# A change to a kernel

A Trainium2 kernel in raw Bass. Each change is traced through the code before it is run; then its result is given, and at the end why.

## The inputs

From the reference program:

~~~python
kernel_name = 'mk_adaln_d2_jaxref_r8_f45a03'
~~~

The reference program's inputs, by name, type and shape:

~~~text
L0_attn_data: float32 [1, 2048, 512]
L0_attn_mask: int32 [512, 512]
L0_attn_weight: float32 [512, 512]
L0_attn_bias: float32 [512]
L0_ffn_gate_w: float32 [1376, 512]
L0_ffn_up_w: float32 [1376, 512]
L0_ffn_down_w: float32 [512, 1376]
L0_ffn_gate_a: float32 [16, 512]
L0_ffn_gate_b: float32 [1376, 16]
L0_ffn_up_a: float32 [16, 512]
L0_ffn_up_b: float32 [1376, 16]
L0_ffn_down_a: float32 [16, 1376]
L0_ffn_down_b: float32 [512, 16]
L0_c: float32 [1, 512]
L0_wmod: float32 [512, 3072]
L1_attn_W_in: float32 [2048, 512]
L1_attn_conv_w: float32 [1024, 4]
L1_attn_conv_b: float32 [1024]
L1_attn_W_x: float32 [64, 1024]
L1_attn_W_dt: float32 [1024, 32]
L1_attn_b_dt: float32 [1024]
L1_attn_A_log: float32 [1024, 16]
L1_attn_D: float32 [1024]
L1_attn_W_out: float32 [512, 1024]
L1_ffn_base_W: float32 [512, 512]
L1_ffn_router_W: float32 [8, 512]
L1_ffn_lora_A: float32 [8, 512, 16]
L1_ffn_lora_B: float32 [8, 16, 512]
L1_c: float32 [1, 512]
L1_wmod: float32 [512, 3072]
~~~

## The kernel

This version passes the check below. Parts that the changes do not touch are left out, as marked.

~~~python
from contextlib import ExitStack
from concourse import mybir
F32 = mybir.dt.float32
F16 = mybir.dt.float16
I32 = mybir.dt.int32
U32 = mybir.dt.uint32
ALU = mybir.AluOpType
ACT = mybir.ActivationFunctionType
X = mybir.AxisListType.X
P = 128
T = 2048
D = 512
KD = D // P
HID = 1376
# ... lines 15 to 18 left out
CH = 256
# ... lines 20 to 22 left out
KI = DI // P
NS = 16
RDT = 32
TAPS = 4
NE = 8
ER = NE * LORA
RA = NE + ER
WS = 64.0
LS = WS ** 0.5
DG = 4
NDG = KI // DG
AHEAD = 4
STEPS = NDG * NS
LN_EPS = 1e-5
RMS_EPS = 1e-6
GB_AT = {0: (4, 5), 2: (6, 7)}
YB_AT = {0: (4,), 2: (6,)}
T3_AT = {3: (0,), 4: (1,)}
WO_AT = {1: (2,), 3: (3,), 4: (4,), 5: (5,), 6: (6,), 7: (7,)}
WO_NEXT = {30: (0,), 31: (1,)}
WO_LAST = {19: (0, 0), 20: (0, 1), 21: (1, 0), 23: (1, 1)}
XT_AT = {6 + m: (m,) for m in range(KI)}
T4_AT = {12: (0,), 14: (1,)}
YA_AT = {16: (0,), 17: (2,)}
RA_AT = 18
WX_AT = 17
GA_AT = {18: (0,), 19: (1,), 20: (2,), 21: (3,)}
TSB_AT = 22
DT_AT = {23: (0, 1), 24: (2, 3), 25: (4, 5), 26: (6, 7)}
MID_AT = 26
BASE_AT = {22: (0,), 27: (1,), 28: (2,), 29: (3,)}
# ... lines 54 to 59 stand in the diff
    return k * per + (j + 1)
def build(nc, A, out):
    with ExitStack() as ctx:
        def sb(name, shape, dt=F32, c=ctx):
            return c.enter_context(nc.sbuf_tensor(name, shape, dt))
        def ps(name, shape, c):
            return c.enter_context(nc.psum_tensor(name, shape, F32))
        def sems(names, c=ctx):
            return {n: c.enter_context(nc.semaphore(n)) for n in names.split()}
        x2_dram = nc.dram_tensor("x2_scratch", (T, D), F32, kind="Internal").ap()
        bt_dram = nc.dram_tensor("bt_scratch", (NCH, 1, (NS + C_TO) * CH), F32, kind="Internal").ap()
        wi_h = sb("wi_h", [P, KD, 2 * DI], F16)
        wi_l = sb("wi_l", [P, KD, 2 * DI], F16)
        wo = sb("wo", [P, KI, D])
        ba_h = sb("ba_h", [P, KD, D], F16)
        ba_l = sb("ba_l", [P, KD, D], F16)
        lb = sb("lb", [P, D])
        wx = sb("wx", [P, KI, RDT + 2 * NS])
        ra_h = sb("ra_h", [P, KD, RA], F16)
        ra_l = sb("ra_l", [P, KD, RA], F16)
        ident = sb("ident", [P, P])
        mhalf = sb("mhalf", [P, 8])
        epsilon = sb("epsilon", [P, TT])
        ones = sb("ones", [P, CH], F16)
        b_in = sb("b_in", [P, KI])
        silu_c = sb("silu_c", [P, 2, KD])
        h_h = sb("h_h", [P, KD, CH], F16)
        h_l = sb("h_l", [P, KD, CH], F16)
        x2 = sb("x2", [P, TT, D])
        taps = sb("taps", [P, KI, TAPS + 1])
# ... lines 90 to 119 left out
def products(pe, out, left, right, first=True, last=True):
# ... lines 121 to 126 left out
def layer_0(nc, A, x2_dram, W, c, sb, ps, sems):
# ... lines 128 to 137 left out
    RING = 3
    sil = sb("sil", [P, RING, CH], F32, c)
    hT = sb("hT", [P, TT, KD, P], F32, c)
    hid = sb("hid", [P, RING, CH], F32, c)
# ... lines 142 to 169 left out
    S = sems("x_loaded xb_done stats_done aggr_done veps_done rstd_done norm_done hT_done t_mm t_hi t_lo "
             "lin_mm o_used x1_done x1r_done gu_mm sil_done hid_done hid_hi hid_lo down_mm x2_done "
             "wm_loaded wm_used st_loaded st_pre st_hi st_used prep_step prep_sum prep_mm prep_read "
             "cvec_loaded act_begun dve_begun wmod_0 wmod_1 wmod_2 wmod_used mod_done stage_0 stage_1 stage_2 stage_3 stage_4 stage_5 "
             "stage_pre stage_hi stage_lo stage_lo_p lora_loaded lora_hi lora_split lora_mm d_loaded "
             "mask_mm bias_loaded", c)
# ... lines 176 to 192 left out
    SLOT = (0, 1, 2, 3, 4, 5, 0, 1, 2, 3, 0, 1, 2, 3)
# ... lines 194 to 219 left out
    def _(sp):
        def mod_0(i):
            if i in (2, 3):
                sp.wait_ge(S["wmod_used"], i - 1)
            elif i == 5:
# ... lines 225 to 342 left out
    def _(pe):
        pe.wait_ge(W["const_loaded"], 32)
        def turn(e):
            for t in range(TT):
# ... lines 347 to 350 left out
                elif e:
# ... lines 352 to 355 left out
        def modulation(i):
# ... lines 357 to 359 left out
            elif i in (3, 4):
                pe.wait_ge(S["mod_done"], i)
            elif i == 5:
# ... lines 363 to 373 left out
        def lora(n):
# ... lines 375 to 378 left out
            elif n == G1:
# ... lines 380 to 481 left out
    def _(act):
# ... lines 483 to 498 left out
        def silu(k, m):
# ... lines 500 to 502 left out
            nc.scalar.activation(sil[0:rows, m % RING], ps_gu[0:rows, m % 4, 0], ACT.Silu, scale=1.0 / WS)\
              .then_inc(S["sil_done"], 1)
        def hidden_high(k, m):
# ... lines 506 to 509 left out
            nc.scalar.activation(hid_h[0:rows, m], hid[0:rows, m % RING], ACT.Copy).then_inc(S["hid_hi"], 1)
# ... lines 511 to 573 left out
    def _(pool):
# ... lines 575 to 598 left out
        def hidden_low(k, m):
            rows = hid_rows(m)
            pool.wait_ge(S["hid_hi"], value(k, KH, m))
            nc.gpsimd.tensor_tensor(hid_l[0:rows, m], hid[0:rows, m % RING], hid_h[0:rows, m], ALU.subtract)\
# ... lines 603 to 630 left out
    def _(dve):
# ... lines 632 to 651 left out
        def hidden(k, m):
# ... lines 653 to 655 left out
            nc.vector.scalar_tensor_tensor(hid[0:rows, m % RING], ps_gu[0:rows, m % 4, 1], 1.0 / WS,
                                           sil[0:rows, m % RING], ALU.mult, ALU.mult).then_inc(S["hid_done"], 1)
# ... lines 658 to 838 left out
        def add_lora(n):
            dve.wait_ge(stage_in[SLOT[n]], slot_use(n))
            dve.wait_ge(S["lora_mm"], n if n == G0 else n - 1)
            st = early[SLOT[n]][:, 0:HID]
            nc.vector.scalar_tensor_tensor(st, st, WS, ps_lora[:, 0:HID], ALU.mult, ALU.add).then_inc(S["stage_pre"], 1)
# ... lines 844 to 847 left out
        def add_down_lora(q):
            tiles, piece, rows, _, st = pair(q)
# ... lines 850 to 852 left out
            nc.vector.scalar_tensor_tensor(st, st, WS, ps_o[0:rows, 0:len(tiles)].rearrange("p t n -> p (t n)"), ALU.mult, ALU.add)\
# ... lines 854 to 908 left out
                    add_down_lora(m - 1)
                if k == 0 and m == 2:
                    adaln_0(5)
                if m == 0:
                    dve.wait_ge(S["x_loaded"], (k + 1) * 16 + 16)
                    statistics(k * 2 + 2, xa)
                if m == 1:
                    if not last:
                        dve.wait_ge(S["xb_done"], k + 2)
                    normalise(k * 2 + 2, xa)
                if m == T1_AFTER:
                    low(k * 2 + 2, h1_h, h1_l, ps_t if last else hT)
                if m == LIN_AFTER and not last:
                    add_linear(k + 1, False)
                    statistics(k * 2 + 3, x1)
                if m == LIN_AFTER + 1 and not last:
                    normalise(k * 2 + 3, x1)
                prep(k, m)
            add_swiglu(k, 0, last)
            if not last:
                low(k * 2 + 3, h2_h, h2_l, hT)
            add_swiglu(k, 1, last)
def layer_1(nc, A, x2_dram, bt_dram, out, W, c, sb, ps, sems):
    xa = sb("xn", [P, TT, D], F32, c)
    x3, h3_h, h3_l = W["x2"], W["h_h"], W["h_l"]
    taps, d_vec, b_dt, expert = W["taps"], W["d_vec"], W["b_dt"], W["expert"]
    a_neg = sb("a_neg", [P, KI, NS], F32, c)
    diag_t = sb("diag_t", [P, KI, TAPS, P], F32, c)
    w_dt = sb("w_dt", [P, DI], F32, c)
    hist = sb("hist", [P, KI, TAPS - 1], F32, c)
# ... lines 939 to 945 stand in the diff
    c_cur = sb("c_cur", [P, TT, NS], F32, c)
    msq = sb("msq", [P, TT, 3], F32, c)
    mse = sb("mse", [P, TT, 3], F32, c)
    rms = sb("rms", [P, TT, 3], F32, c)
    tsb = sb("tsb", [P, CH], F32, c)
    ss_t = sb("ss_t", [RDT + 2 * NS, CH], F32, c)
    b_all = sb("b_all", [P, NS, CH], F32, c)
    c_all = sb("c_all", [P, KC, CH], F32, c)
# ... lines 954 to 960 stand in the diff
    carry = sb("carry", [P, STEPS, DG], F32, c)
    decay0 = sb("decay0", [P, KI // 2, NS], F32, c)
    fold = sb("fold", [P, STEPS, DG // 2], F32, c)
    acc = sb("acc", [P, TT, DI], F32, c)
    y = sb("y", [P, KI, CH], F32, c)
    stats = sb("stats1", [P, TT, 6], F32, c)
    mv = sb("mv1", [P, TT, 2], F32, c)
    veps = sb("veps1", [P, TT], F32, c)
    rstd = sb("rstd1", [P, TT], F32, c)
    nm = sb("nm", [P, TT], F32, c)
    nmr = sb("nmr", [P, TT], F32, c)
    rl = sb("rl", [P, TT, RA], F32, c)
    top = sb("top", [P, TT, 8], F32, c)
    top_at = sb("top_at", [P, TT, 8], U32, c)
    at = sb("at", [P, TT, 2], F32, c)
    gap = sb("gap", [P, TT], F32, c)
    e2 = sb("e2", [P, TT], F32, c)
    e2p = sb("e2p", [P, TT], F32, c)
    w12 = sb("w12", [P, TT, 2], F32, c)
    wd = sb("wd", [P, 2, TT, NE], F32, c)
    mid = sb("mid", [P, TT, ER], F32, c)
    mid_t = sb("mid_t", [P, TT, P], F32, c)
    ps_a = ps("ps_a", [P, DG, CH], c)
    ps_h = ps("ps_h", [P, TT, D], c)
    ps_m = ps("ps_m", [P, 2, D], c)
    ps_s = ps("ps_s", [P, D], c)
    ps_o = ps("ps_o1", [P, D], c)
    S = sems("w1_loaded begun diag_done diag_more aexp_done aneg_done "
             "xa_loaded x3_loaded stats_a aggr_a veps_a rstd_a nm_a nmr_a norm_a "
             "stats_b aggr_b veps_b rstd_b nm_b nmr_b norm_b "
             "t3_mm t3_hi t3_lo gate_mm gate_th gate_sg x_mm xw_done conv_pe tanh_done u_done wx_mm ss_in ss_mm pad_done "
             "sq_done ms_done me_done rms_done ssn_done tsb_mm tsb_done bt_stored b_0 b_1 b_2 b_3 "
             "du_done dt_mm dt_abs dt_exp dt_ln dt_done dtu_done c_done "
             "exp_half db_mul dbu_done decay0_done fold_done scan_half carry_done hT_done hT_used init_done hc_done hc_used c_in "
# ... lines 995 to 1003 left out
    def on_pool(s):
        return C_FROM <= s % NS < C_TO
    def use_of_step(s):
        return (s // NS) * (NS - KC + 1) + s % NS - (KC - 1 if s % NS >= C_TO else 0)
    def use_of_join(g):
        return g * (NS - KC + 1) + C_FROM
    def on_pool_before(i, s):
        return i * (NDG * KC) + (s // NS) * KC + s % NS - C_FROM
    def half_at(i, s, half):
        return (i * STEPS + s) * 2 + (half + 1)
# ... lines 1014 to 1018 left out
        if first and m in (2, 3):
# ... lines 1020 to 1028 left out
    def _(sp):
# ... lines 1030 to 1034 left out
        def spread_b(n, first):
            sp.wait_ge(S["tsb_done"], n + 1)
            sp.dma_start(bt_dram[n].rearrange("a (s t) -> (a s) t", s=NS + C_TO), tsb[RDT:RDT + NS + C_TO, :]).then_inc(S["bt_stored"], 16)
            sp.wait_ge(S["bt_stored"], n * 16 + 16)
            for q in range(4):
                if not first:
                    sp.wait_ge(S["dbu_done"], (n - 1) * STEPS + (NS + BQ * q + BQ))
# ... lines 1042 to 1044 left out
                if q == 0:
                    if not first:
                        sp.wait_ge(S["hc_done"], n * (NDG * KC))
                    sp.dma_start(c_all[:], bt_dram[n][:, (NS + C_FROM) * CH:].to_broadcast([P, KC * CH])
# ... lines 1049 to 1083 left out
    def _(pe):
# ... lines 1085 to 1118 left out
        def gate_tile(n, m, first=False):
# ... lines 1120 to 1122 left out
            elif m == 0:
                pe.wait_ge(S["u_done"], n * KI + (KI - 1))
            elif m == 1:
                pe.wait_ge(S["ss_in"], n + 1)
            elif m in (4, 5):
# ... lines 1128 to 1134 left out
        def dt_tile(n, m, first=False):
# ... lines 1136 to 1139 left out
            elif m % 2 == 0:
# ... lines 1141 to 1155 left out
        def turn_tsb(n):
            take_s(S["tsb_done"], n + 1)
            pe.sem_inc(W["met_pe"], 1)
            for t in range(TT):
                tr = pe.transpose(ps_s[0:RDT + NS + C_TO, t * P:(t + 1) * P], ssn[:, t, 0:RDT + NS + C_TO], W["ident"][:])
            tr.then_inc(S["tsb_mm"], 1)
        def convolve(n, m, first=False):
            pe.wait_ge(S["xw_done"], n * (3 * KI) + (3 * m + 3))
            if first:
                pe.wait_ge(*((S["diag_done"], (m + 1) * TAPS) if m < DG else (S["diag_more"], (m - DG + 1) * TAPS)))
# ... lines 1166 to 1172 left out
        def init_acc(i, g):
            pe.wait_ge(S["du_done"], i * NDG + (g + 1))
            for t in range(TT):
                for j in range(DG):
                    tr = pe.matmul(ps_h[:, t, j * P:(j + 1) * P], ab[:, g * DG + j, t * P:(t + 1) * P], W["ident"][:], is_transpose=True,
                                   start=False, stop=False, skip_group_check=True)
            tr.then_inc(S["init_done"], 1)
        def add_h(i, s):
            begin, last = s % NS == C_FROM, s % NS == C_TO - 1
            pe.wait_ge(S["hc_done"], on_pool_before(i, s) + 1)
            for t in range(TT):
                if begin:
                    bank_free(i, use_of_join(s // NS), t, False)
                for j in range(DG):
                    tr = pe.matmul(ps_h[:, t, j * P:(j + 1) * P], h[:, s % RING, j, t * P:(t + 1) * P], W["ident"][:],
                                   is_transpose=True, start=(begin and j == 0), stop=last, skip_group_check=True)
                if last:
                    tr.then_inc(S["hT_done"], 1)
            if not last:
                tr.then_inc(S["hc_used"], 1)
        def turn_h(i, s, first):
            pe.wait_ge(S["scan_half"], half_at(i, s, 1))
            for t in range(TT):
                bank_free(i, use_of_step(s), t, first)
                for j in range(DG):
                    tr = pe.transpose(ps_h[:, t, j * P:(j + 1) * P], h[:, s % RING, j, t * P:(t + 1) * P], W["ident"][:])
                tr.then_inc(S["hT_done"], 1)
        def turn_y(i, m):
            take_s(S["y_done"], value(i, KI // 2, m // 2))
            if m % DG == 0:
                pe.wait_ge(S["hT_used"], turned_at(i, use_of_step(NS - 1 if m == 0 else STEPS - 1), TT - 1))
# ... lines 1204 to 1207 left out
        def out_projection(p, q, first=False):
# ... lines 1209 to 1245 left out
                        pe.wait_ge(S["out_done"], p * TT)
                tok = slice(t * P, (t + 1) * P)
                products(pe, ps_o[:, t * RA:(t + 1) * RA], [(h4_h[:, k, tok], h4_l[:, k, tok]) for k in range(KD)],
                         [(W["ra_h"][:, k], W["ra_l"][:, k]) for k in range(KD)], True, False)
                mm = pe.matmul(ps_o[:, t * RA:(t + 1) * RA], W["ones"][0:2, 0:P], W["rb"], start=False, stop=True)
            mm.then_inc(S["ra_mm"], 1)
        def turn_mid(p):
            take_s(S["mid_in"], p + 1)
            pe.wait_ge(S["mid_done"], p + 1)
            for t in range(TT):
                tr = pe.transpose(ps_s[:, t * P:(t + 1) * P], mid[:, t, :], W["ident"][:])
            tr.then_inc(S["mid_mm"], 1)
        def experts(p, q):
            t, part = q // 2, q % 2
            tok = slice(t * P, (t + 1) * P)
            left = [(h4_h[:, k, tok], h4_l[:, k, tok]) for k in range(KD)]
            right = [(W["ba_h"][:, k], W["ba_l"][:, k]) for k in range(KD)]
            if part == 0:
                if t == 0:
                    pe.wait_ge(S["rl_done"], p + 1)
                else:
                    pe.wait_ge(S["out_done"], p * TT + 1)
                products(pe, ps_o[:], left[:2], right[:2], True, False)
                return
            products(pe, ps_o[:], left[2:], right[2:], False, False)
            pe.matmul(ps_o[:], W["ones"][64:66, 0:P], W["bb"], start=False, stop=False)
            pe.wait_ge(S["mid_in"], p + 1)
            pe.matmul(ps_o[:], mid_t[:, t], W["lb"][:], start=False, stop=True).then_inc(S["base_mm"], 1)
        def iteration(i, p, n, first, second):
            for s in range(STEPS):
# ... lines 1276 to 1284 stand in the diff
                        turn_y(p, m)
                for m in GB_AT.get(s, ()):
                    gate_tile(i, m)
                if n is not None:
                    for t in T3_AT.get(s, ()):
                        turn_in_a(n, t)
                    for m in at_slot(XT_AT, s, 2):
                        convolve(n, m)
                if p is not None:
                    for q in WO_AT.get(s, ()):
                        out_projection(p, q)
                for m in YA_AT.get(s, ()):
                    turn_y(i, m)
                if n is not None and s == WX_AT:
                    wx(n)
                if n is not None and s == WX_AT + 1:
                    turn_ss(n)
                if p is not None:
                    for t in T4_AT.get(s, ()):
                        turn_in_b(p, t)
                if n is not None and s == TSB_AT:
                    turn_tsb(n)
                if n is not None:
                    for m in GA_AT.get(s, ()):
                        gate_tile(n, m)
                if p is not None and s == RA_AT:
                    pe.wait_ge(S["t4_lo"], p * TT + TT)
                    router(p)
                if n is not None:
                    for m in DT_AT.get(s, ()):
                        dt_tile(n, m)
                if n is not None:
                    for m in XT_AT.get(s, ()):
                        x_tile(n, m, False)
                if p is not None and s == MID_AT:
                    turn_mid(p)
                if p is not None:
                    for q in BASE_AT.get(s, ()):
                        experts(p, q)
                if n is not None:
                    for q in WO_NEXT.get(s, ()):
                        out_projection(i, q, first)
                elif s in WO_LAST:
# ... lines 1328 to 1336 stand in the diff
                convolve(0, m - 2, True)
            x_tile(0, m, True)
            if m == 2:
                convolve(0, 0, True)
        convolve(0, KI - 2, True)
        convolve(0, KI - 1, True)
        wx(0)
        turn_ss(0)
        gate_tile(0, 0, True)
        gate_tile(0, 1, True)
        turn_tsb(0)
        pe.wait_ge(S["w1_loaded"], 16 * 2)
        for m in range(KI):
            dt_tile(0, m, True)
        gate_tile(0, 2, True)
        gate_tile(0, 3, True)
        iteration(0, None, 1, True, False)
        iteration(1, 0, 2, False, True)
        with pe.Fori(2, LASTC) as i:
            last_s[0] = (S["mid_in"], i - 1)
            iteration(i, i - 1, i + 1, False, False)
        last_s[0] = (S["mid_in"], LASTC - 1)
        iteration(LASTC, LASTC - 1, None, False, False)
        for m in range(DG, KI, 2):
            turn_y(LASTC, m)
        for part, t in ((2, 0), (2, 1), (3, 0), (3, 1)):
            out_projection_last(part, t)
        for t in range(TT):
            turn_in(LASTC, t, ps_h[:, t], S["t4_mm"], S["norm_b"])
        router(LASTC, True)
        experts_last()
    @block.scalar
    def _(act):
        def exps(i, s, first):
            g, st = s // NS, s % NS
            if st == 0:
                act.wait_ge(S["dt_done"], i * 2 + (g + 1))
            for half in range(2):
                if not (first and s == 0):
                    act.wait_ge(S["scan_half"], i * (2 * STEPS) + (2 * s + half - 1))
                if half:
                    if s:
                        keep_state(i, s - 1)
                    elif not first:
                        keep_state(i - 1, STEPS - 1)
                for j in (2 * half, 2 * half + 1):
                    m = g * DG + j
                    ex = nc.scalar.activation(ps_a[:, j, j % 2:], dt[:, m, j % 2:], ACT.Exp, scale=a_neg[:, m, st:st + 1])
                ex.then_inc(S["exp_half"], 1)
        def first_decay(n, g):
            act.wait_ge(S["dt_done"], n * 2 + (g + 1))
            for m in (g * DG + 1, g * DG + 3):
                op = nc.scalar.activation(decay0[:, m // 2, :], a_neg[:, m, :], ACT.Exp, scale=dt[:, m, 0:1])
            op.then_inc(S["decay0_done"], 1)
        def keep_state(i, s):
            act.wait_ge(S["scan_half"], half_at(i, s, 1))
            nc.scalar.activation(carry[:, s, :], h[:, s % RING, :, CH - 1], ACT.Copy).then_inc(S["carry_done"], 1)
# ... lines 1394 to 1420 left out
        def gate_tanh(i, m, first=False):
# ... lines 1422 to 1427 left out
        def dt_abs(n, m, first=False):
# ... lines 1429 to 1431 left out
            if not first and m == DG:
                act.wait_ge(S["init_done"], n * NDG)
                act.wait_ge(S["dt_done"], n * 2)
            top = dt[:, m] if m < DG else relu[:, m - DG]
            nc.scalar.activation(top, dt_bank(m), ACT.Relu, bias=b_dt[:, m:m + 1])
            nc.scalar.activation(ab[:, m], dt_bank(m), ACT.Abs, bias=b_dt[:, m:m + 1]).then_inc(S["dt_abs"], 1)
        def dt_decay(n, g):
            grp = slice(g * DG, (g + 1) * DG)
            act.wait_ge(S["dt_abs"], n * KI + (g + 1) * DG)
            nc.scalar.activation(ab[:, grp], ab[:, grp], ACT.Exp, scale=-1.0).then_inc(S["dt_exp"], 1)
        def dt_log(n, g):
            grp = slice(g * DG, (g + 1) * DG)
            act.wait_ge(S["dt_exp"], n * 2 + (g + 1))
            nc.scalar.activation(ab[:, grp], ab[:, grp], ACT.Ln, bias=1.0).then_inc(S["dt_ln"], 1)
        def d_u(n, g):
            act.wait_ge(S["dt_done"], n * 2 + (g + 1))
            for j in range(DG):
                m = g * DG + j
# ... lines 1450 to 1459 left out
        def tsb_in(n):
            act.wait_ge(S["tsb_mm"], n + 1)
            nc.scalar.activation(tsb[0:RDT + NS + C_TO, :], ps_s[0:RDT + NS + C_TO, 0:CH], ACT.Copy).then_inc(S["tsb_done"], 1)
# ... lines 1463 to 1539 left out
        def iteration(i, p, n, first):
            for s in range(STEPS):
# ... lines 1542 to 1544 left out
            others(i, p, n, first, STEPS - 1)
# ... lines 1546 to 1559 left out
        for m in range(DG):
            dt_abs(0, m, True)
        dt_decay(0, 0)
        dt_log(0, 0)
        for m in range(DG, KI):
            dt_abs(0, m, True)
        act.wait_ge(S["aneg_done"], 1)
        act.wait_ge(S["begun"], 3)
        first_decay(0, 0)
        iteration(0, None, 1, True)
        iteration(1, 0, 2, False)
        with act.Fori(2, LASTC) as i:
            iteration(i, i - 1, i + 1, False)
        iteration(LASTC, LASTC - 1, None, False)
        for t in range(TT):
            act.wait_ge(S["nmr_b"], NCH + t)
            nc.scalar.activation(xa[:, t], x3[:, t], ACT.Identity, scale=rstd[:, t:t + 1], bias=nmr[:, t:t + 1])\
              .then_inc(S["norm_b"], 1)
        for t in range(TT):
            high(LASTC, t, S["t4_mm"], S["t4_hi"], h4_h, ps_h[:, t])
        router_in(LASTC)
        router_exp(LASTC)
        mid_in(LASTC)
    @block.gpsimd
    def _(pool):
        def db(i, s, first):
            g, st = s // NS, s % NS
            if st % BQ == 0 and g == 0:
                pool.wait_ge(b_in[st // BQ], i * 16 + 16)
            if st == 0:
# ... lines 1590 to 1596 stand in the diff
            nc.gpsimd.tensor_tensor(head, head, fold[:, s, :], ALU.add).then_inc(S["dbu_done"], 1)
        def fold_carry(n, g, first=False):
            pool.wait_ge(S["decay0_done"], n * 2 + (g + 1))
            if not first:
                pool.wait_ge(S["carry_done"], n * STEPS if g else (n - 1) * STEPS + NS)
            steps = slice(g * NS, (g + 1) * NS)
            nc.gpsimd.tensor_tensor(fold[:, steps, :], decay0[:, g * 2:g * 2 + 2, :].rearrange("p a n -> p n a"),
                                    carry[:, steps, :].rearrange("p n (a b) -> p n a b", b=2)[:, :, :, 1], ALU.mult)\
              .then_inc(S["fold_done"], 1)
            pool.wait_ge(S["fold_done"], n * 2 + (g + 1))
        def weigh_h(i, s):
            if s == C_FROM:
                pool.wait_ge(S["c_in"], i * 16 + 16)
            pool.wait_ge(S["carry_done"], i * STEPS + s + 1)
            nc.gpsimd.tensor_tensor(h[:, s % RING], h[:, s % RING], c_all[:, s % NS - C_FROM, :].unsqueeze(1).to_broadcast([P, DG, CH]),
                                    ALU.mult).then_inc(S["hc_done"], 1)
        def inv_std_last(t):
            one = slice(t, t + 1)
            pool.wait_ge(S["aggr_b"], LASTC * TT + (t + 1))
            nc.gpsimd.tensor_tensor(veps[:, one], mv[:, t, 1:2], W["epsilon"][:, one], ALU.add).then_inc(S["veps_b"], 1)
            pool.wait_ge(S["veps_b"], NCH + t)
            nc.gpsimd.tensor_tensor(rstd[:, one], veps[:, one], W["mhalf"][:, one], ALU.pow).then_inc(S["rstd_b"], 1)
            pool.wait_ge(S["rstd_b"], NCH + t)
            nc.gpsimd.tensor_tensor(nm[:, one], mv[:, t, 0:1], rstd[:, one], ALU.mult).then_inc(S["nm_b"], 1)
            pool.wait_ge(S["nm_b"], NCH + t)
            nc.gpsimd.tensor_tensor(nmr[:, one], nm[:, one], W["mhalf"][:, 3 * TT:3 * TT + 1], ALU.mult).then_inc(S["nmr_b"], 1)
        def inv_std(n, aggr, ve, rs, nm_done, nmr_done):
            pool.wait_ge(aggr, n * TT + TT)
            nc.gpsimd.tensor_tensor(veps[:], mv[:, :, 1], W["epsilon"][:], ALU.add).then_inc(ve, 1)
            pool.wait_ge(ve, n + 1)
# ... lines 1627 to 1642 left out
        def dt_add(n, g, first=False):
            pool.wait_ge(S["dt_ln"], n * 2 + (g + 1))
            if g and not first:
                pool.wait_ge(S["exp_half"], n * (2 * STEPS))
            grp = slice(g * DG, (g + 1) * DG)
            nc.gpsimd.tensor_tensor(dt[:, grp], relu[:] if g else dt[:, grp], ab[:, grp], ALU.add).then_inc(S["dt_done"], 1)
        def gap_of(p):
            pool.wait_ge(S["top_at_done"], p * TT + TT)
            nc.gpsimd.tensor_tensor(gap[:], top[:, :, 1], top[:, :, 0], ALU.subtract).then_inc(S["gap_done"], 1)
            nc.gpsimd.tensor_copy(at[:], top_at[:, :, 0:2]).then_inc(S["at_done"], 1)
        def weigh(p, last=False):
            pool.wait_ge(S["e2_done"], p + 1)
            pool.sem_inc(W["met_pool"], 1)
            nc.gpsimd.tensor_scalar(e2p[:], e2[:], 1.0, None, ALU.add).then_inc(S["weigh_step"], 1)
            pool.wait_ge(S["weigh_step"], p * 8 + 1)
            nc.gpsimd.tensor_tensor(w12[:, :, 0], e2p[:], W["mhalf"][:, 3 * TT:3 * TT + TT], ALU.pow).then_inc(S["weigh_step"], 1)
            pool.wait_ge(S["weigh_step"], p * 8 + 2)
            nc.gpsimd.tensor_tensor(w12[:, :, 1], w12[:, :, 0], e2[:], ALU.mult).then_inc(S["weigh_step"], 1)
            if last:
                return
            pool.wait_ge(S["weigh_step"], p * 8 + 3)
            pool.wait_ge(S["at_done"], p + 1)
            pool.sem_inc(W["met_pool"], 1)
            for t in range(TT):
                for b in range(2):
                    nc.gpsimd.tensor_scalar(wd[:, b, t], expert[:], at[:, t, b:b + 1], w12[:, t, b:b + 1],
                                            ALU.is_equal, ALU.mult).then_inc(S["weigh_step"], 1)
            pool.wait_ge(S["weigh_step"], p * 8 + 7)
            nc.gpsimd.tensor_tensor(wd[:, 0], wd[:, 0], wd[:, 1], ALU.add).then_inc(S["weigh_step"], 1)
            pool.wait_ge(S["weigh_step"], p * 8 + 8)
            nc.gpsimd.tensor_tensor(mid.rearrange("p t (e r) -> p t e r", e=NE),
                                    rl[:, :, NE:].rearrange("p t (e r) -> p t e r", e=NE),
                                    wd[:, 0].unsqueeze(3).to_broadcast([P, TT, NE, LORA]), ALU.mult).then_inc(S["mid_done"], 1)
# ... lines 1676 to 1689 stand in the diff
                gap_of(p)
            if p is not None and s == RA_AT + 8:
# ... lines 1692 to 1702 stand in the diff
                db(i, s, first)
                if n is not None and s == WX_AT + 7:
                    rms_pow(n)
                if s >= AHEAD - 1 and on_pool(s - (AHEAD - 1)):
                    weigh_h(i, s - (AHEAD - 1))
                others(i, p, n, first, s)
        nc.gpsimd.memset(w_dt[:], 0.0).then_inc(S["pad_done"], 1)
        nc.gpsimd.memset(tsb[:], 0.0).then_inc(S["pad_done"], 1)
        for m in range(DG, KI):
            for tap in range(TAPS):
                nc.gpsimd.tensor_scalar(diag_t[:, m, tap], W["ident"][:], taps[:, m, tap:tap + 1], None, ALU.mult)\
                  .then_inc(S["diag_more"], 1)
        nc.gpsimd.memset(fold[:, 0:NS, :], 0.0).then_inc(S["fold_done"], 1)
        rms_pow(0)
        pool.wait_ge(S["begun"], 3)
        pool.wait_ge(S["fold_done"], 1)
        iteration(0, None, 1, True)
        iteration(1, 0, 2, False)
        with pool.Fori(2, LASTC) as i:
            iteration(i, i - 1, i + 1, False)
        iteration(LASTC, LASTC - 1, None, False)
        for t in range(TT):
            inv_std_last(t)
        gap_of(LASTC)
        weigh(LASTC, True)
    @block.vector
    def _(dve):
        def scans(i, s, first):
            dve.wait_ge(S["dbu_done"], value(i, STEPS, s))
            if not (first and s < RING):
                dve.wait_ge(S["carry_done"], i * STEPS + (s - RING + 1))
                old = (s - RING) % STEPS
                k = i if s >= RING else i - 1
                if old % NS == C_TO - 1:
                    dve.wait_ge(S["hT_done"], turned_at(k, use_of_join(old // NS), TT - 1))
                elif on_pool(old):
                    dve.wait_ge(S["hc_used"], k * (NDG * (KC - 1)) + (old // NS) * (KC - 1) + old % NS - C_FROM + 1)
                else:
                    dve.wait_ge(S["hT_done"], turned_at(k, use_of_step(old), TT - 1))
            for half in range(2):
                dve.wait_ge(S["exp_half"], half_at(i, s, half))
                two = slice(2 * half, 2 * half + 2)
                nc.vector.tensor_tensor_scan(h[:, s % RING, two].rearrange("p j t -> p (j t)"),
                                             ps_a[:, two].rearrange("p j t -> p (j t)"),
                                             dbu[:, s % AHEAD, two].rearrange("p j t -> p (j t)"),
                                             carry[:, s, 2 * half:2 * half + 1], ALU.mult, ALU.add).then_inc(S["scan_half"], 1)
        def add_state(i, s, first=False):
            g, st, use = s // NS, s % NS, use_of_step(s)
            if st == 0 and not first:
                dve.wait_ge(S["y_mm"], (i - 1) * (KI // 2) + (g + 1) * (DG // 2))
            for t in range(TT):
                dve.wait_ge(S["hT_done"], turned_at(i, use, t))
                part = acc[:, t, g * DG * P:(g + 1) * DG * P]
                c_t = c_cur[:, t, st:st + 1]
                if st == 0:
                    op = nc.vector.tensor_scalar(part, ps_h[:, t], c_t, None, ALU.mult)
                else:
                    dve.wait_ge(S["hT_used"], i * (USES * TT) + (use * TT + t - 1))
                    op = nc.vector.scalar_tensor_tensor(part, ps_h[:, t], c_t, part, ALU.mult, ALU.add)
                op.then_inc(S["hT_used"], 1)
        def join_acc(i, g):
            use = use_of_join(g)
            for t in range(TT):
                dve.wait_ge(S["hT_done"], turned_at(i, use, t))
                dve.wait_ge(S["hT_used"], i * (USES * TT) + (use * TT + t - 1))
                part = acc[:, t, g * DG * P:(g + 1) * DG * P]
                nc.vector.tensor_tensor(part, ps_h[:, t], part, ALU.add).then_inc(S["hT_used"], 1)
        def statistics(n, src, st, ag):
            for t in range(TT):
                nc.vector.bn_stats(stats[:, t], src[:, t]).then_inc(st, 1)
            for t in range(TT):
                dve.wait_ge(st, n * TT + (t + 1))
                dve.sem_inc(W["met_dve"], 1)
                nc.vector.bn_aggr(mv[:, t], stats[:, t]).then_inc(ag, 1)
        def low(n, t, hi, lo, src, dst, bank):
            dve.wait_ge(hi, n * TT + (t + 1))
            tok = slice(t * P, (t + 1) * P)
            nc.vector.tensor_tensor(dst[:, :, tok], bank.rearrange("p (k q) -> p k q", k=KD), src[:, :, tok],
                                    ALU.subtract).then_inc(lo, 1)
        def make_u(n, m):
            dve.wait_ge(S["tanh_done"], value(n, KI, m))
            nc.vector.scalar_tensor_tensor(u[:, m], th[:, m % 2], 1.0, x_bank(m), ALU.add, ALU.mult).then_inc(S["u_done"], 1)
        def make_sg(i, m, first=False):
            dve.wait_ge(S["gate_th"], value(i, KI, m))
            if not first:
                dve.wait_ge(S["y_done"], (i - 1) * (KI // 2) + (m // 2 + 1))
            nc.vector.scalar_tensor_tensor(sg[:, m], th[:, m % 2], 1.0, gate_bank(m, first), ALU.add, ALU.mult).then_inc(S["gate_sg"], 1)
        def mean_squares(n):
            dve.wait_ge(S["sq_done"], n * 2 + 2)
            dve.sem_inc(W["met_dve"], 1)
            nc.vector.tensor_reduce(msq[:, :, 0:1], ssn[:, :, 0:RDT].unsqueeze(2), X, ALU.add).then_inc(S["ms_done"], 1)
            nc.vector.tensor_reduce(msq[:, :, 1:3], ssn[:, :, RDT:].rearrange("p t (b s) -> p t b s", b=2), X, ALU.add)\
              .then_inc(S["ms_done"], 1)
        def rms_apply(n):
            dve.wait_ge(S["rms_done"], n + 1)
            wide = ps_s[:, 0:TT * 64].rearrange("p (t w) -> p t w", t=TT)
            nc.vector.tensor_tensor(ssn[:, :, 0:RDT], wide[:, :, 0:RDT], rms[:, :, 0:1].to_broadcast([P, TT, RDT]), ALU.mult)\
              .then_inc(S["ssn_done"], 1)
            for t in range(TT):
                op = nc.vector.tensor_tensor(ssn[:, t, RDT:].rearrange("p (b s) -> p b s", b=2),
                                             wide[:, t, RDT:].rearrange("p (b s) -> p b s", b=2),
                                             rms[:, t, 1:3].unsqueeze(2).to_broadcast([P, 2, NS]), ALU.mult)
            op.then_inc(S["ssn_done"], 1)
        def weigh_last():
            dve.wait_ge(S["weigh_step"], LASTC * 8 + 3)
            dve.wait_ge(S["at_done"], NCH)
            dve.sem_inc(W["met_dve"], 1)
            for t in range(TT):
                for b in range(2):
                    nc.vector.tensor_scalar(wd[:, b, t], expert[:], at[:, t, b:b + 1], w12[:, t, b:b + 1],
                                            ALU.is_equal, ALU.mult).then_inc(S["weigh_step"], 1)
            dve.wait_ge(S["weigh_step"], LASTC * 8 + 7)
            nc.vector.tensor_tensor(wd[:, 0], wd[:, 0], wd[:, 1], ALU.add).then_inc(S["weigh_step"], 1)
            dve.wait_ge(S["weigh_step"], LASTC * 8 + 8)
            nc.vector.tensor_tensor(mid.rearrange("p t (e r) -> p t e r", e=NE),
                                    rl[:, :, NE:].rearrange("p t (e r) -> p t e r", e=NE),
                                    wd[:, 0].unsqueeze(3).to_broadcast([P, TT, NE, LORA]), ALU.mult).then_inc(S["mid_done"], 1)
        def first_dt():
# ... lines 1821 to 1827 stand in the diff
                                           ALU.mult, ALU.mult).then_inc(S["y_done"], 1)
        def add_out_projection(p, t):
            dve.wait_ge(S["wo_mm"], value(p, TT, t))
            dve.wait_ge(S["x3_loaded"], p * 16 + 16)
            nc.vector.tensor_tensor(x3[:, t], ps_o[:], x3[:, t], ALU.add).then_inc(S["x3_done"], 1)
        def choose(p):
            dve.wait_ge(S["rl_done"], p + 1)
            dve.sem_inc(W["met_dve"], 1)
            for t in range(TT):
                nc.vector.max(top[:, t], rl[:, t, 0:NE]).then_inc(S["top_done"], 1)
            for t in range(TT):
                dve.wait_ge(S["top_done"], p * TT + (t + 1))
                dve.sem_inc(W["met_dve"], 1)
                nc.vector.max_index(top_at[:, t], top[:, t], rl[:, t, 0:NE]).then_inc(S["top_at_done"], 1)
        def add_experts(p, t):
            dve.wait_ge(S["base_mm"], value(p, TT, t))
            nc.vector.scalar_tensor_tensor(x3[:, t], ps_o[:], 1.0 / WS, x3[:, t], ALU.mult, ALU.add).then_inc(S["out_done"], 1)
        def iteration(i, p, n, first, second):
# ... lines 1846 to 1853 stand in the diff
                if n is not None:
                    for m in at_slot(XT_AT, s, 4):
                        make_u(n, m)
# ... lines 1857 to 1864 stand in the diff
                        make_y(p, m)
                if first and s == 2:
                    make_sg(0, 2, True)
                    make_sg(0, 3, True)
                for m in at_slot(GB_AT, s, 2):
                    make_sg(i, m, first)
                if n is not None:
                    for t in at_slot(T3_AT, s, 2):
                        low(n - 1, t, S["t3_hi"], S["t3_lo"], h3_h, h3_l, t3_bank(t))
                if p is not None and s == 4:
                    add_out_projection(p, 0)
                if p is not None and s == 8:
                    add_out_projection(p, 1)
                if p is not None and s == 9:
                    dve.wait_ge(S["x3_done"], p * TT + TT)
                    statistics(p, x3, S["stats_b"], S["aggr_b"])
                for m in at_slot(YA_AT, s):
                    make_y(i, m)
                if n is not None:
                    for m in at_slot(GA_AT, s, 2):
                        make_sg(n, m)
                if p is not None:
                    for t in at_slot(T4_AT, s, 2):
                        low(p, t, S["t4_hi"], S["t4_lo"], h4_h, h4_l, ps_o[:])
                if n is not None and s == WX_AT + 3:
                    mean_squares(n)
                if n is not None and s == WX_AT + 5:
                    rms_apply(n)
                if p is not None and s == RA_AT + 2:
                    choose(p)
                if p is not None:
# ... lines 1896 to 1902 stand in the diff
        nc.vector.memset(ps_a[:].rearrange("p (a b) t -> p a b t", b=2)[:, :, 1, 0:1], 0.0).then_inc(S["begun"], 1)
        for m in range(DG):
            for tap in range(TAPS):
                nc.vector.tensor_scalar(diag_t[:, m, tap], W["ident"][:], taps[:, m, tap:tap + 1], None, ALU.mult)\
                  .then_inc(S["diag_done"], 1)
        dve.wait_ge(S["begun"], 3)
        for m in range(KI):
            make_u(0, m)
        mean_squares(0)
        rms_apply(0)
        make_sg(0, 0, True)
        make_sg(0, 1, True)
        dve.wait_ge(S["aexp_done"], 1)
        nc.vector.tensor_scalar(a_neg[:], a_neg[:], -1.0, None, ALU.mult).then_inc(S["aneg_done"], 1)
        first_dt()
        iteration(0, None, 1, True, False)
        iteration(1, 0, 2, False, True)
        with dve.Fori(2, LASTC) as i:
            iteration(i, i - 1, i + 1, False, False)
        iteration(LASTC, LASTC - 1, None, False, False)
        add_state(LASTC, STEPS - 1)
        for m in range(DG, KI, 2):
            make_y(LASTC, m)
        for t in range(TT):
            dve.wait_ge(S["wo_mm"], value(LASTC, TT, t))
            if t == 0:
                dve.wait_ge(S["x3_loaded"], NCH * 16)
            nc.vector.tensor_tensor(x3[:, t], ps_m[:, t], x3[:, t], ALU.add).then_inc(S["x3_done"], 1)
            dve.wait_ge(S["x3_done"], value(LASTC, TT, t))
            nc.vector.bn_stats(stats[:, t], x3[:, t]).then_inc(S["stats_b"], 1)
            dve.wait_ge(S["stats_b"], value(LASTC, TT, t))
            dve.sem_inc(W["met_dve"], 1)
            nc.vector.bn_aggr(mv[:, t], stats[:, t]).then_inc(S["aggr_b"], 1)
        for t in range(TT):
            low(LASTC, t, S["t4_hi"], S["t4_lo"], h4_h, h4_l, ps_h[:, t])
        choose(LASTC)
        weigh_last()
        for t in range(TT):
            dve.wait_ge(S["base_mm"], value(LASTC, TT, t))
            nc.vector.scalar_tensor_tensor(x3[:, t], ps_m[:, t], 1.0 / WS, x3[:, t], ALU.mult, ALU.add).then_inc(S["out_done"], 1)
def kernel(**inputs):
# ... lines 1944 to 1946 left out
    I = {k: np.asarray(v) for k, v in inputs.items()}
# ... lines 1948 to 1992 left out
~~~

## The check

Each version is built for the chip and then run in the instruction-level simulator with its race detector on. The run must end, and the outputs must be finite and agree with the reference within bounds. A version can fail by a data race, a semaphore race, a deadlock, NaN or inf, wrong values, a read of memory that it has not written, or a refusal by the build. The simulator fills memory that was never written with NaN and refuses most reads of bytes that still belong to an earlier tile.

## Change 1, to the kernel above

~~~diff
--- before.py
+++ after.py
@@ -54,6 +54,7 @@
 KC = 4
 C_FROM = 4
 C_TO = C_FROM + KC
+ADD_AT = {C_FROM + 1: C_FROM, C_FROM + 3: C_FROM + 1, C_FROM + 4: C_FROM + 2, C_FROM + 5: C_FROM + 3}
 def hid_rows(m):
     return min(P, HID - m * P)
 def value(k, per, j):
@@ -939,7 +940,7 @@
     xw = sb("xw", [P, 2, TAPS - 1 + CH], F32, c)
     th = sb("th", [P, 2, CH], F32, c)
     u = sb("u", [P, KI, CH], F32, c)
-    RING = 3
+    RING = 4
     h4_h = sb("h4_h", [P, KD, CH], F16, c)
     h4_l = sb("h4_l", [P, KD, CH], F16, c)
     ssn = sb("ssn", [P, TT, RDT + 2 * NS], F32, c)
@@ -954,7 +955,7 @@
     ab = sb("ab", [P, KI, CH], F32, c)
     relu = sb("relu", [P, DG, CH], F32, c)
     dt = sb("dt", [P, KI, CH], F32, c)
-    dtu = sb("dtu", [P, KI, CH], F32, c)
+    dtu = sb("dtu", [P, DG, CH], F32, c)
     sg = sb("sg", [P, KI, CH], F32, c)
     dbu = sb("dbu", [P, AHEAD, DG, CH], F32, c)
     h = sb("h", [P, RING, DG, CH], F32, c)
@@ -1276,9 +1277,9 @@
                 st = s % NS
                 if st < C_FROM:
                     turn_h(i, s, first)
-                elif st in (C_TO + 1, C_TO + 2):
-                    turn_h(i, s - 1, False)
-                elif st > C_TO + 2:
+                elif st in (C_TO + 2, C_TO + 3):
+                    turn_h(i, s - (2 if st == C_TO + 2 else 1), False)
+                elif st > C_TO + 3:
                     turn_h(i, s, False)
                 if p is not None:
                     for m in YB_AT.get(s, ()):
@@ -1328,9 +1329,11 @@
                     out_projection_last(*WO_LAST[s])
                 if st == C_TO - 1:
                     init_acc(i, s // NS)
-                if C_FROM < st <= C_TO:
-                    add_h(i, s - 1)
+                if st in ADD_AT:
+                    add_h(i, s - st + ADD_AT[st])
                 if st == C_TO + 2:
+                    turn_h(i, s - 1, False)
+                if st == C_TO + 3:
                     turn_h(i, s, False)
         for m in range(KI):
             if m > 2:
@@ -1590,7 +1593,7 @@
                 pool.wait_ge(S["dtu_done"], i * 2 + (g + 1))
             if not (first and s < AHEAD):
                 pool.wait_ge(S["scan_half"], i * (2 * STEPS) + 2 * (s - AHEAD + 1))
-            nc.gpsimd.tensor_tensor(dbu[:, s % AHEAD], dtu[:, g * DG:(g + 1) * DG],
+            nc.gpsimd.tensor_tensor(dbu[:, s % AHEAD], dtu[:],
                                     b_all[:, st, :].unsqueeze(1).to_broadcast([P, DG, CH]), ALU.mult).then_inc(S["db_mul"], 1)
             pool.wait_ge(S["db_mul"], value(i, STEPS, s))
             head = dbu[:, s % AHEAD].rearrange("p (a b) t -> p a b t", b=2)[:, :, 1, 0]
@@ -1676,14 +1679,13 @@
         def dt_u(n, g):
             pool.wait_ge(S["dt_done"], n * 2 + (g + 1))
             grp = slice(g * DG, (g + 1) * DG)
-            nc.gpsimd.tensor_tensor(dtu[:, grp], dt[:, grp], u[:, grp], ALU.mult).then_inc(S["dtu_done"], 1)
+            pool.wait_ge(S["db_mul"], (n * 2 + g) * NS)
+            nc.gpsimd.tensor_tensor(dtu[:], dt[:, grp], u[:, grp], ALU.mult).then_inc(S["dtu_done"], 1)
         def others(i, p, n, first, s):
             if s == 3:
                 dt_add(i, 1, first)
             if n is not None and s == 4:
                 inv_std_a(n - 1)
-            if s == 5:
-                dt_u(i, 1)
             if p is not None and s == 12:
                 inv_std_b(p)
             if p is not None and s == RA_AT + 5:
@@ -1692,11 +1694,12 @@
                 weigh(p)
             if s == 8:
                 fold_carry(i, 1, first)
+            if s == NS - 1:
+                dt_u(i, 1)
             if n is not None and s == STEPS - 3:
                 dt_add(n, 0)
-            if n is not None and s == STEPS - 2:
+            if n is not None and s == STEPS - 1:
                 dt_u(n, 0)
-            if n is not None and s == STEPS - 1:
                 fold_carry(n, 0)
         def iteration(i, p, n, first):
             for s in range(STEPS):
@@ -1821,7 +1824,7 @@
             dve.wait_ge(S["dt_ln"], 1)
             nc.vector.tensor_tensor(dt[:, 0:DG], dt[:, 0:DG], ab[:, 0:DG], ALU.add).then_inc(S["dt_done"], 1)
             dve.wait_ge(S["dt_done"], 1)
-            nc.vector.tensor_tensor(dtu[:, 0:DG], dt[:, 0:DG], u[:, 0:DG], ALU.mult).then_inc(S["dtu_done"], 1)
+            nc.vector.tensor_tensor(dtu[:], dt[:, 0:DG], u[:, 0:DG], ALU.mult).then_inc(S["dtu_done"], 1)
         def make_y(i, m):
             dve.wait_ge(S["y_mm"], value(i, KI // 2, m // 2))
             nc.vector.scalar_tensor_tensor(y[:, m:m + 2], ps_s[:].rearrange("p (k q) -> p k q", k=2), 0.5 / WS, sg[:, m:m + 2],
@@ -1846,8 +1849,6 @@
             for s in range(STEPS):
                 scans(i, s, first)
                 st = s % NS
-                if st == C_TO + 1:
-                    join_acc(i, s // NS)
                 if n is not None and s == 0:
                     dve.wait_ge(S["xa_loaded"], n * 16)
                     statistics(n - 1, xa, S["stats_a"], S["aggr_a"])
@@ -1857,8 +1858,12 @@
                 if s == 1:
                     dve.wait_ge(S["c_done"], i + 1)
                 if st == C_TO + 2:
+                    join_acc(i, s // NS)
+                elif st == C_TO + 3:
+                    add_state(i, s - 3)
+                elif st == C_TO + 4:
                     add_state(i, s - 2)
-                elif (st <= C_FROM or st > C_TO + 2) and not (first and s == 0):
+                elif (st <= C_FROM or st > C_TO + 4) and not (first and s == 0):
                     add_state(i if s else i - 1, (s - 1) % STEPS, first)
                 if p is not None:
                     for m in at_slot(YB_AT, s):
@@ -1896,7 +1901,9 @@
                     for q in at_slot(BASE_AT, s):
                         if q % 2:
                             add_experts(p, q // 2)
-                if st == C_TO + 2:
+                if st == C_TO + 3:
+                    add_state(i, s - 2)
+                if st == C_TO + 4:
                     add_state(i, s - 1)
         nc.vector.memset(hist[:], 0.0).then_inc(S["begun"], 1)
         nc.vector.memset(carry[:], 0.0).then_inc(S["begun"], 1)
~~~

### Trace

1. Hunks in order.
- Constants: a new table `ADD_AT` = {5: 4, 7: 5, 8: 6, 9: 7}.
- `RING` in `layer_1` goes 3 to 4, so `h` gains a slot.
- `dtu` shrinks from KI to DG groups.
- PE: the start-of-step `turn_h` moves to st 10 (step s-2) and st 11 (step s-1), then st > 11.
- PE, end of step: `add_h` follows `ADD_AT`; `turn_h(s-1)` at st 10 and `turn_h(s)` at st 11.
- Pool `db` reads all of `dtu`.
- Pool `dt_u` gains a `db_mul` wait and writes all of `dtu`.
- Pool `others`: `dt_u(i, 1)` moves from s 5 to s 15; `dt_u(n, 0)` moves from s 30 to s 31, before `fold_carry(n, 0)`.
- DVE `first_dt` writes `dtu[:]`.
- DVE: `join_acc` moves from st 9 to st 10; `add_state` is shifted at st 11 and 12, with two end-of-step calls.

2. Space and shapes. `h` grows by 4*256*4 = 4096 bytes per partition and `dtu` shrinks by 4*256*4 = 4096. The net is zero. All `dtu` operands are now [P, 4, 256], matching `dt[:, grp]`, `u[:, grp]` and the broadcast `b_all`. Pool still touches SBUF only.

3. Ring of four: does `scans` still wait for the reader of its slot? The tables fix KI = 8, NDG = 2 and STEPS = 32. Scan 8 overwrites step 4 and waits for `hc_used`, count 1 (`add_h(4)`, PE st 5). Scan 9 takes count 2 (`add_h(5)`, st 7), and scan 10 count 3 (st 8). Scan 11 overwrites step 7 and waits for the join's `hT_done` (st 9). The carry wait `i * STEPS + (s - RING + 1)` is i*32+s-3, which is `keep_state(s-4)`. Closed by those waits.

4. Order of PE uses. At st 10 PE turns step 8, then step 9 at the end; at st 11 step 10, then step 11; afterwards step s. `use_of_step(8)` = 8-3 = 5 follows `use_of_join` = 4. DVE consumes the join at 10, steps 8 and 9 at 11, 10 and 11 at 12, and 12 at 13. Every use appears once and in order on both engines.

5. Is there a cycle? End-of-10 `turn_h(9)` needs the bank from `add_state(8)`, which stands early in DVE step 11. Scan 11 needs only `add_h(7)` from PE step 9. PE step 11's `turn_h(10)` needs `add_state(9)`, at the end of DVE step 11. At s = 27 PE reaches `experts(p, 1)` only after `turn_h(26)`, while DVE's `add_state(25)` stands after `add_experts` in the same step. If `at_slot`'s default lag were 0 this would lock; with lag 1 `add_experts(p, 0)` falls at 28 and it does not. The definition of `at_slot` is left out. `bank_free` is left out too. This place could matter only where p is not None, so from iteration 1 on.

6. Accumulation in `ps_h`: `add_h(4)` at st 5 starts the group with `start=(begin and j == 0)`, `init_acc` at the end of st 7 adds with `start=False`, and step 7 closes at st 9. At st 7 `init_acc` precedes `add_h(5)`. The start matmul still comes first, so no bits are cleared mid-group.

7. Single `dtu` buffer. `dt_u(i, 1)` waits for `db_mul` >= (2i+1)*16, meaning that `db(i, 15)` has read the old half. `db(i, 16)` waits for `dtu_done` >= 2i+2. For i = 0: DVE's `first_dt` gives 1 and `dt_u(0, 1)` gives 2. `dt_u(1, 0)` at s 31 waits for `db_mul` >= 32, and `db(1, 0)` for `dtu_done` >= 3. The `dtu` bytes themselves are ordered.

8. The other operands of the moved read: `dt_u(i, 1)` reads `dt[:, 4:8]` and `u[:, 4:8]` of chunk i. The next `dt_add(n, 1)` is at s 3 of the following iteration, behind Pool's own wait for `dtu_done` >= 2i+2 in `db(i, 16)`, so `dt` is safe. Who next writes `u[:, 4:8]`? `make_u(n, m)` with n = i+1 runs on DVE at `at_slot(XT_AT, s, 4)`. `XT_AT = {6 + m: (m,)}`; with the 4 read as a lag, this is s = 10+m: m = 4 at 14, 5 at 15, 6 at 16, 7 at 17. That reading agrees with `WX_AT = 17`, where `wx(n)` needs u. `u` is `[P, KI, CH]`, with no second copy.

9. Does anything hold `make_u(1, 4)` behind `dt_u(0, 1)`? On DVE the step 14 scan waits for `dbu_done` >= 15, which `db(0, 14)` raises; the Pool queue then has `db(0, 15)` before `dt_u(0, 1)`. `make_u` itself waits only for `tanh_done`. Scan 15 waits for `dbu_done` >= 16, still from before `dt_u`. Only scan 16 waits for `dbu_done` >= 17, whose `db(0, 16)` waited for `dtu_done` >= 2. So `make_u` 6 and 7 are ordered after the read, but 4 and 5 are not. Before the change the read stood at Pool s 5, ahead of the `db` steps that scan 14 waits for.

10. Is the opposite order enforced? `dt_u` waits for `dt_done` and `db_mul` >= 16. `db(0, 15)` waited for `scan_half` >= 2*12, which covers scans 0 to 11 only. Neither concerns `make_u(1, 4)`. DVE at step 14 or 15 may therefore overwrite `u[:, 4]` and `u[:, 5]` while Pool reads them or before it does. The Trainium skill's architecture page says that engines run in parallel and synchronise only through semaphores, so their step numbers give no order. If the write came first, the second group's dt*u would use the next chunk's u, which is wrong in value as well.

11. Could a left-out line close it? The lines behind `tanh_done` are left out, and a wait there that covers `dt_u(i, 1)`, such as one on `dtu_done` at 2i+2, would be required. No printed line outside `db` waits on `dtu_done`, and the diff adds none.

12. Weighing. Ring, turn order, accumulation and `dtu` reuse close. The moved `dt_u(i, 1)` leaves its read of `u[:, 4:6]` unordered against `make_u(i+1, 4)` and `make_u(i+1, 5)`, already in iteration 0 at steps 14 and 15, before the uncertain step 27 of iteration 1. Wrong values would be a consequence of the same overlap, and the race detector should name it first. The forecast is a data race on `u`.

Verdict before the run: it fails with a data race (chance of passing: 7 in 100).

### Result

The version failed with a data race.

~~~text
RaceCondition: Single-core race (core 0)
WRITE(u) without proper synchronization with prior op READ(u) which is Pool instruction #222, but this WRITE is only synchronized with Pool instructions through #219.
Prior Instruction I-11757 :  PL TensorTensor wait:S[db_mul]>=16 out=[dt.float32@dtu_set:[[1024, 128], [1, 1024]]] in=[dt.float32@dt_set+1024:[[2048, 128], [1, 1024]], dt.float32@u_set+1024:[[2048, 128], [1, 1024]]] op=AluOpType.mult  update:S[dtu_done]++1
Current Instruction I-12910 : DVE TensorScalarPtr wait:S[tanh_done]>=13 out=[dt.float32@u_set+1024:[[2048, 128], [1, 256]]] in=[dt.float32@th_set:[[512, 128], [1, 256]], 1, dt.float32@ps_m_set+512:[[1024, 128], [1, 256]]] op0=AluOpType.add reverse0=False op1=AluOpType.mult reverse1=False apply_transpose=False is_tensor_scalar_addr=False is_scalar_tensor_tensor=True is_tensor_tensor_scan=False negate_second_output=False  update:S[u_done]++1
~~~

## Trying a fix

Steps 8 to 10 found this. The read is `dt_u(0, 1)`, waiting `db_mul` >= 16; the write at `u_set+1024` is `make_u(1, 4)`, with `tanh_done` >= 13. A repair can make chunk n's first second-group `make_u` wait for `dtu_done` >= 2n.

~~~diff
--- before.py
+++ after.py
@@ -1855,4 +1855,6 @@
                 if n is not None:
                     for m in at_slot(XT_AT, s, 4):
+                        if m == DG:
+                            dve.wait_ge(S["dtu_done"], n * 2)
                         make_u(n, m)
                 if s == 1:
~~~

`dtu_done` reaches 2n with `dt_u(n - 1, 1)`, and `make_u` 5 to 7 follow on the same queue. The new wait stands at DVE step 14, while Pool's `db(i, 15)` needs only scans 0 to 11, so no cycle appears. Groups 0 to 3 stay unguarded; waiting at step 10 would lock. The remaining risk is in the left-out `at_slot` and `bank_free`, around step 27, which the first fault may have hidden. Chance of passing: 86 in 100.

The patched version passed the check.

The run confirms that the wait cures the race on `u` and ends in the simulator; the patched version was not run on a chip. The single wait at `m == DG` also holds `make_u` 5 to 7, of which 6 and 7 were already ordered by scan 16. The wait also holds the DVE work queued behind `make_u(n, 4)` until `dt_u(i, 1)` is done; the overlap of `make_u(n, 4)` with that read was the race itself. `make_u` 0 to 3 need no such wait: the read of `dt_u(i, 0)` stands before `db(i, 0)`, which DVE's scan 0 already awaits. That the new wait stands at step 14 rests on the left-out `at_slot`. No other printed place needs the same mend.

## Why change 1 failed

The deciding rule comes from the Trainium skill's architecture page: engines run in parallel and only semaphores order them.

In the passing kernel `dt_u(i, 1)` stood at Pool step 5, ahead of the `db` instructions whose `dbu_done` DVE's scan 14 awaits, so that wait also covered the read of `u`.

A chip can be harmed: `dt_u` could multiply by the next chunk's `u`. This was not run there.

The trace in hindsight. The forecast was right. Step 9 decided it, and step 10 showed that the opposite order is not enforced either.

Step 8 rested on a guess that `at_slot`'s 4 is a lag; the message fits it: the write of m = 4 is synchronised with Pool through #219 and the read is #222, and the two instructions of `db(0, 15)` fill the place between `db(0, 14)` and `dt_u(0, 1)`. Step 11 left open a wait behind `tanh_done`; the message shows that none sufficed. Step 5's doubt about a lock at s = 27 rested on the unseen `at_slot` default and `bank_free`; the patched version keeps those lines and ended in the simulator.

To carry over. When a change delays an instruction on one engine, check every operand it reads or writes, not only the buffer being resized: find the next conflicting access on another engine and recount whether the waits ahead of that access still reach past the instruction's new place.
